# A change to a kernel

A Trainium2 kernel in Tile for eight cores. Each change is traced through the code before it is run; then its result is given, and at the end why.

## The inputs

From the reference program:

~~~python
kernel_name = 'mk_adaln_d1_jaxref_r8_5e3a0b'
~~~

The reference program's inputs, by name, type and shape, before any split over the cores:

~~~text
L0_attn_x: bfloat16 [4, 1024, 128]
L0_attn_W_q: bfloat16 [128, 128]
L0_attn_W_k: bfloat16 [128, 128]
L0_attn_W_v: bfloat16 [128, 128]
L0_attn_W_o: bfloat16 [128, 128]
L0_ffn_sg: bfloat16 [352, 128]
L0_ffn_su: bfloat16 [352, 128]
L0_ffn_sd: bfloat16 [128, 352]
L0_ffn_rg: bfloat16 [7, 352, 128]
L0_ffn_ru: bfloat16 [7, 352, 128]
L0_ffn_rd: bfloat16 [7, 128, 352]
L0_ffn_wr: bfloat16 [7, 128]
L0_ffn_rb: bfloat16 [7]
L0_c: bfloat16 [4, 128]
L0_wmod: bfloat16 [128, 768]
~~~

## The kernel

This version passes the check below.

~~~python
import numpy as np
import ml_dtypes
import concourse.bass as bass
import concourse.tile as tile
from concourse import mybir
BF = mybir.dt.bfloat16
F32 = mybir.dt.float32
I32 = mybir.dt.int32
U32 = mybir.dt.uint32
ALU = mybir.AluOpType
ACT = mybir.ActivationFunctionType
AX = mybir.AxisListType
NT = 22
I_DIM = 352
EPS = 1e-5
def input_shard_spec():
    return {
        "L0_attn_x": (("core_a", "core_b"), None, None),
        "L0_c": (("core_a", "core_b"), None),
    }
def _tables():
    bf = ml_dtypes.bfloat16
    d = 8
    inv = 10000.0 ** (-2.0 * np.arange(4, dtype=np.float64) / d)
    pos = np.arange(1024, dtype=np.float64)
    ang = pos[None, :] * inv[:, None]
    cos = np.cos(ang)
    sin = np.sin(ang)
    ck = np.zeros((128, 1024))
    sk = np.zeros((128, 1024))
    for p in range(128):
        i = (p % 8) // 2
        ck[p] = cos[i]
        sk[p] = -sin[i] if p % 2 == 0 else sin[i]
    tok = np.arange(1792)
    tok = tok // 128 * 128 + tok % 64 * 2 + tok % 128 // 64
    cp_, sp_ = ck[:, tok[:1024]], sk[:, tok[:1024]]
    ktab = np.concatenate([cp_[:, :512], sp_[:, :512], cp_[:, 512:], sp_[:, 512:]], axis=1).astype(bf)
    sc = 1.0 / np.sqrt(8.0)
    qtab = np.zeros((2, 128, 128 + 512 * 2))
    k = np.arange(128)[:, None]
    i = np.arange(64)[None, :]
    j = tok[None, :]
    kk = tok[:128, None]
    mrow = np.zeros((2, 128, 1792))
    for par in range(2):
        mrow[par] = np.where(j <= 2 * k + par + 768, 0.0, -1e30)
        qtab[par, :, 0:64] = np.where(kk <= 2 * i + par, 0.0, -30000.0)
        qtab[par, :, 64:128] = np.where(kk <= 2 * i + par, 1.0, 0.0)
        for g in range(2):
            sl = slice(512 * g + par, 512 * g + 512, 2)
            qtab[par, :, 128 + 512 * g : 384 + 512 * g] = ck[:, sl] * sc
            qtab[par, :, 384 + 512 * g : 640 + 512 * g] = sk[:, sl] * sc
    qtab = qtab.astype(bf)
    cst = np.zeros((128, 128 + 128 + 16 + 8))
    cst[:, 0:128] = np.eye(128)
    for p in range(128):
        cst[p ^ 1, 128 + p] = 1.0
        cst[p, 256 + p // 8] = 1.0
    cst[:, 272:280] = np.arange(8)[None, :]
    return ktab, qtab, cst.astype(bf), mrow.astype(bf)
def kernel(tc, ins, outs):
    nc = tc.nc
    out = outs[0]
    V, S, G, T = nc.vector, nc.scalar, nc.gpsimd, nc.tensor
    ktab_np, qtab_np, cst_np, mrow_np = _tables()
    mrow_d = nc.inline_tensor(mrow_np, name="mrow")
    ktab_d = nc.inline_tensor(ktab_np, name="ktab")
    qtab_d = nc.inline_tensor(qtab_np, name="qtab")
    cst_d = nc.inline_tensor(cst_np, name="cst")
    x_in = ins["L0_attn_x"]
    with (
        tc.sbuf_pool(name="const", bufs=1) as cp,
        tc.sbuf_pool(name="work", bufs=2) as wp,
        tc.sbuf_pool(name="pp", bufs=8) as pp,
        tc.psum_pool(name="acc", bufs=1) as ap,
        tc.psum_pool(name="aux", bufs=1) as xp,
        tc.tile_pool(name="dram", bufs=2, space=bass.MemoryType.DRAM) as dp,
    ):
        NOSYNC = mybir.DependencyInfo(mybir.DependencyClass.NoSync, mybir.DependencyReason.DATA)
        def after(a, b):
            tc.add_manual_dep(a.ins, b.ins.name, NOSYNC, reason="order")
        def aux(shape, dt=F32, name="aux"):
            return xp.tile(shape, dt, tag="aux", name=name)
        zz = cp.tile([128, 288], BF, name="zz")
        V.memset(zz[:], 0.0)
        hp_cm = tc.psum_pool(name="hp", bufs=6)
        hp = hp_cm.__enter__()
        def head(shape, dt=F32, name="head"):
            return hp.tile(shape, dt, tag="hp", name=name)
        wmt = head([128, 512], name="warm")
        def warm(n):
            for _ in range(n):
                T.matmul(wmt[:, 0:256], zz[:, 0:128], zz[:, 0:256], start=True, stop=True)
        with tc.manual_schedule(engines={mybir.EngineType.PE}):
            parp = T.snap(T.partition_id() % 2)
            warm(11)
        xt = cp.tile([128, 2, 2, 2, 128], BF, name="xt")
        xv = x_in[0, :, :].rearrange("(f k p j) d -> f k p j d", f=2, k=2, j=2)
        cst = cp.tile([128, 280], BF, name="cst")
        cT = cp.tile([128, 1], BF, name="cT")
        wmod = cp.tile([128, 768], BF, name="wmod")
        wnat = cp.tile([128, 4, 128], BF, name="wnat")
        ktab = cp.tile([128, 2, 2, 512], BF, name="ktab")
        qtab = cp.tile([128, 1152], BF, name="qtab")
        xq = cp.tile([128, 4, 128], BF, name="xq")
        gT = cp.tile([128, 1, NT * 128], BF, name="gT")
        uT = cp.tile([128, 1, NT * 128], BF, name="uT")
        dnat = cp.tile([128, NT * 128], BF, name="dnat")
        dsc = cp.tile([128, NT * 128], BF, name="dsc")
        dT = cp.tile([128, NT, 128], BF, name="dT")
        usp = cp.tile([128, 12, 128], BF, name="usp")
        wr = cp.tile([16, 128], BF, name="wr")
        rb = cp.tile([128, 8], BF, name="rb")
        epst = cp.tile([128, 1], F32, name="epst")
        V.memset(epst[:], EPS)
        V.memset(wr[:], 0.0)
        V.memset(rb[:], -1e30)
        sp = nc.sync
        S.preload_act_table_set("natural_log_exp_and_others")
        wn = ["L0_attn_W_q", "L0_attn_W_k", "L0_attn_W_v", "L0_attn_W_o"]
        ktv = ktab_d[:, :].rearrange("p (f c t) -> p f c t", f=2, c=2)
        sp.dma_start(out=xt[:, 0], in_=xv[0].rearrange("k p j d -> p k j d"))
        sp.dma_start(out=cT[:], in_=ins["L0_c"][:, :].rearrange("o d -> d o"))
        sp.dma_start(out=cst[:], in_=cst_d[:, :])
        sp.dma_start(out=wnat[:, 1, :], in_=ins[wn[1]][:, :])
        sp.dma_start(out=wmod[:, 0:256], in_=ins["L0_wmod"][:, 0:256])
        sp.dma_start(out=wnat[:, 0, :], in_=ins[wn[0]][:, :])
        sp.dma_start(out=ktab[:, 0, :, :], in_=ktv[:, 0, :, :])
        sp.dma_start(out=wnat[:, 2, :], in_=ins[wn[2]][:, :])
        apar = S.snap(S.partition_id() % 2)
        S.dma_start(out=qtab[:, 0:640], in_=qtab_d[bass.ds(apar, 1), :, 0:640].squeeze(0))
        pid = sp.partition_id()
        par = sp.snap(pid % 2)
        sp.dma_start(out=wmod[:, 256:768], in_=ins["L0_wmod"][:, 256:768])
        sp.dma_start(out=xt[:, 1], in_=xv[1].rearrange("k p j d -> p k j d"))
        sp.dma_start(out=ktab[:, 1, :, :], in_=ktv[:, 1, :, :])
        sp.dma_start(out=qtab[:, 640:1152], in_=qtab_d[bass.ds(par, 1), :, 640:1152].squeeze(0))
        sp.dma_start(out=wnat[:, 3, :], in_=ins[wn[3]][:, :])
        xqv = x_in[0, :, :].rearrange("(b p two) d -> two p b d", two=2, p=128)
        sp.dma_start(out=xq[:], in_=xqv[bass.ds(par, 1), :, :, :].squeeze(0))
        sp.dma_start(out=wr[0:7, :], in_=ins["L0_ffn_wr"][:, :])
        sp.dma_start(out=rb[:, 0:7], in_=ins["L0_ffn_rb"][:].unsqueeze(0).to_broadcast([128, 7]))
        sp.dma_start(out=dnat[:, 0:352], in_=ins["L0_ffn_sd"][:, :])
        sp.dma_start(
            out=dnat[:, 352:2816].rearrange("h (e i) -> h e i", e=7),
            in_=ins["L0_ffn_rd"][:, :, :].rearrange("e h i -> h e i"),
        )
        for t, s_, r_ in ((gT, "L0_ffn_sg", "L0_ffn_rg"), (uT, "L0_ffn_su", "L0_ffn_ru")):
            sp.dma_start_transpose(out=t[:, :, 0:352], in_=ins[s_][:, :])
            sp.dma_start_transpose(out=t[:, :, 352:2816], in_=ins[r_][:, :, :].rearrange("e i h -> (e i) h"))
        ident = cst[:, 0:128]
        perm = cst[:, 128:256]
        hmask = cst[:, 256:272]
        iota8 = cst[:, 272:280]
        mhalf = cp.tile([128, 4], F32, name="mhalf")
        G.memset(mhalf[:], -0.5)
        einv = cp.tile([128, 2], F32, name="einv")
        G.memset(einv[:], float(np.exp(-1.0)))
        hmf = cp.tile([128, 16], F32, name="hmf")
        G.tensor_copy(hmf[:], hmask)
        hmx = cp.tile([128, 16, 256], BF, name="hmx")
        G.tensor_copy(hmx[:], hmask.unsqueeze(2).to_broadcast([128, 16, 256]))
        maskd = qtab[:, 0:64]
        keep = qtab[:, 64:128]
        sg = cp.tile([128, 3], F32, name="sg")
        sc = cp.tile([128, 2], BF, name="sc")
        mod = cp.tile([128, 6], F32, name="mod")
        modc = cp.tile([128, 4], F32, name="modc")
        def mod_part(i0, i1):
            pm = aux([128, 512], name="pm")
            for i in range(i0, i1):
                T.matmul(pm[:, 2 * i : 2 * i + 2], wmod[:, i * 128 : i * 128 + 128], sc[:], start=True, stop=True)
            return pm
        def mod_sum(pm, i0, i1):
            V.tensor_reduce(mod[:, i0:i1], pm[:, 2 * i0 : 2 * i1].rearrange("p (i t) -> p i t", t=2), AX.X, ALU.add)
        pws = [ap.tile([128, 2, 128], BF, tag="acc", name="pw")] + [head([128, 2, 128], BF, name="pw") for _ in range(2)]
        wT = cp.tile([128, 5, 128], BF, name="wT")
        def wtrans(j):
            for i in range(1 if j == 2 else 2):
                T.transpose(pws[j][:, i, :], wnat[:, (1, 0, 2)[j], :], perm if i else ident)
        def wcopy(j):
            n = 1 if j == 2 else 2
            S.activation(wT[:, 2 * j : 2 * j + n, :], pws[j][:, 0:n, :], ACT.Copy)
        hT = cp.tile([128, 1024], BF, name="hT")
        kT = cp.tile([128, 1024], BF, name="kT")
        vau = cp.tile([128, 8, 16, 9], BF, name="vau")
        qm = cp.tile([128, 16, 2, 256], BF, name="qm")
        pz4 = [cp.tile([128, 4, 256], BF, name=f"pz4_{i}") for i in range(3)]
        pz16 = [cp.tile([128, 16, 128], BF, name=f"pz16_{i}") for i in range(2)]
        G.memset(vau[:], 1.0)
        for t in pz4 + pz16:
            G.memset(t[:, :, 0:64], 0.0)
        q3 = [cp.tile([128, 256], BF, name=f"q3_{hf}") for hf in range(2)]
        xh = [cp.tile([128, 4, 128], BF, name=f"xh_{hf}") for hf in range(2)]
        xf = [xt[:, hf].rearrange("p k j d -> p (k j) d") for hf in range(2)]
        mvs = [cp.tile([128, 4, 2], F32, name=f"mv_{hf}") for hf in range(2)]
        rss = [cp.tile([128, 4], F32, name=f"rs_{hf}") for hf in range(2)]
        def stats(hf):
            st = wp.tile([128, 4, 6], F32, name="st")
            for k in range(4):
                V.bn_stats(st[:, k, :], xf[hf][:, k, :])
            for k in range(4):
                V.bn_aggr(mvs[hf][:, k, :], st[:, k, :])
        def xhat(hf, k):
            V.tensor_scalar(xh[hf][:, k, :], xf[hf][:, k, :], mvs[hf][:, k, 0:1], rss[hf][:, k : k + 1], ALU.subtract, ALU.mult)
        def hT_out(hf, k):
            return hT[:, hf * 512 + k * 256 : hf * 512 + k * 256 + 256].rearrange("p (h j t) -> p j h t", h=2, j=2)
        def ptv(a):
            return a.rearrange("p j (h t) -> p j h t", h=2)
        def two(wi, rhs, pa_, pb_):
            T.matmul(pa_, wT[:, wi, :], rhs, start=True, stop=True)
            T.matmul(pb_, wT[:, wi + 1, :], rhs, start=True, stop=True)
        def rope(pa_, pb_, tc_, ts_, dst):
            t1 = wp.tile([128, 256], BF, name="t1")
            t2 = wp.tile([128, 256], BF, name="t2")
            V.tensor_tensor(t1[:], pa_, tc_, ALU.mult)
            V.tensor_tensor(t2[:], pb_, ts_, ALU.mult)
            return V.tensor_tensor(dst, t1[:], t2[:], ALU.add)
        def krhs(hf, k):
            c = hf * 512 + k * 256
            tb = ktab[:, hf, :, k * 256 : k * 256 + 256]
            return hT[:, c : c + 256], tb[:, 0, :], tb[:, 1, :], kT[:, c : c + 256]
        def qrhs(hf):
            o = 128 + 512 * hf
            return hT[:, hf * 512 : hf * 512 + 512].rearrange("p (k j t) -> p k j t", k=4, j=2)[:, :, bass.ds(parp, 1), :].squeeze(2), qtab[:, o : o + 256], qtab[:, o + 256 : o + 512], q3[hf][:]
        def kpart(hf, k):
            pb = aux([128, 2, 256], name="pk")
            r, tc_, ts_, dst = krhs(hf, k)
            two(0, r, pb[:, 0, :], pb[:, 1, :])
            rope(pb[:, 0, :], pb[:, 1, :], tc_, ts_, dst)
        def mask(hf, h, n=1, c=0, w=256):
            if n == 1:
                return V.tensor_scalar(qm[:, h, hf, :], q3[hf][:], hmask[:, h : h + 1], None, ALU.mult)
            return V.tensor_tensor(
                qm[:, h : h + n, hf, c : c + w],
                q3[hf][:, c : c + w].unsqueeze(1).to_broadcast([128, n, w]),
                hmx[:, h : h + n, 0:w],
                ALU.mult,
            )
        def vmm(hf):
            pv = aux([128, 4, 128], name="pv")
            for k in range(4):
                T.matmul(pv[:, k, :], hT[:, hf * 512 + k * 128 : hf * 512 + k * 128 + 128], wT[:, 4, :], start=True, stop=True)
            return vau[:, hf * 4 : hf * 4 + 4, :, 0:8], pv[:].rearrange("p k (h d) -> p k h d", d=8)
        def front0():
            stats(0)
            S.activation(sg[:, 0:1], cT[:], ACT.Exp, scale=-1.0)
            S.activation(sg[:, 1:2], sg[:, 0:1], ACT.Ln, bias=1.0)
            S.activation(sg[:, 2:3], sg[:, 1:2], ACT.Exp, scale=-1.0)
            V.tensor_tensor(sg[:, 0:1], sg[:, 2:3], cT[:], ALU.mult)
            V.tensor_copy(sc[:, 0:1], sg[:, 0:1])
            V.tensor_tensor(sc[:, 1:2], sg[:, 0:1], sc[:, 0:1], ALU.subtract)
            rr = wp.tile([128, 4], F32, name="rr")
            S.activation(rr[:], mvs[0][:, :, 1], ACT.Ln, bias=epst[:, 0:1])
            S.activation(rss[0][:], rr[:], ACT.Exp, scale=-0.5)
            wtrans(0)
            pm = mod_part(0, 2)
            mr = wp.tile([128, 1], F32, name="mr")
            V.scalar_tensor_tensor(mr[:], mvs[0][:, 3, 0:1], -1.0, rss[0][:, 3:4], ALU.mult, ALU.mult)
            S.activation(xh[0][:, 3, :], xf[0][:, 3, :], ACT.Identity, scale=rss[0][:, 3:4], bias=mr[:])
            wcopy(0)
            pts = [head([128, 2, 128], BF, name="pt")[:] for _ in range(2)]
            xhat(0, 0)
            mod_sum(pm, 0, 2)
            xhat(0, 1)
            V.tensor_scalar(modc[:, 0:1], mod[:, 1:2], 1.0, None, ALU.add)
            xhat(0, 2)
            for k in range(4):
                T.transpose(pts[k // 2][:, k % 2, :], xh[0][:, k, :], ident)
                if k == 1:
                    wtrans(1)
                    wcopy(1)
            V.tensor_scalar(hT_out(0, 0), ptv(pts[0]), modc[:, 0:1], mod[:, 0:1], ALU.mult, ALU.add)
            S.activation(hT_out(0, 1), ptv(pts[1]), ACT.Identity, scale=modc[:, 0:1], bias=mod[:, 0:1])
            warm(3)
            pk = [head([128, 256], name="pk")[:] for _ in range(4)]
            kr, kc, ks, kd = krhs(0, 0)
            two(0, kr, pk[0], pk[1])
            warm(1)
            qr, qc, qs, qd = qrhs(0)
            two(2, qr, pk[2], pk[3])
            t = [wp.tile([128, 256], BF, name=f"hr{i}", bufs=1) for i in range(4)]
            V.tensor_tensor(t[0][:], pk[0], kc, ALU.mult)
            wtrans(2)
            S.activation(t[1][:], pk[1], ACT.Copy)
            S.activation(t[3][:], pk[3], ACT.Copy)
            wcopy(2)
            dst, src = vmm(0)
            V.tensor_tensor(t[2][:], pk[2], qc, ALU.mult)
            V.tensor_tensor(t[1][:], t[1][:], ks, ALU.mult)
            V.tensor_tensor(t[3][:], t[3][:], qs, ALU.mult)
            V.tensor_tensor(kd, t[0][:], t[1][:], ALU.add)
            V.tensor_tensor(qd, t[2][:], t[3][:], ALU.add)
            S.activation(qm[:, 3, 0, :], q3[0][:], ACT.Copy, scale=hmf[:, 3:4])
            S.activation(dst, src, ACT.Copy)
            warm(4)
            for h in range(3):
                mask(0, h)
            for h in (4, 8, 12):
                mask(0, h, 4)
        def front1():
            stats(1)
            rr = wp.tile([128, 4], F32, name="rr")
            V.tensor_scalar_add(rr[:], mvs[1][:, :, 1], EPS)
            G.tensor_tensor(rss[1][:], rr[:], mhalf[:], ALU.pow)
            yield
            for k in range(4):
                xhat(1, k)
            yield
            ptb = aux([128, 4, 128], BF, name="pt")
            for k in range(4):
                T.transpose(ptb[:, k, :], xh[1][:, k, :], ident)
            for k in range(2):
                V.tensor_scalar(hT_out(1, k), ptv(ptb[:, 2 * k : 2 * k + 2, :]), modc[:, 0:1], mod[:, 0:1], ALU.mult, ALU.add)
            yield
            pb = aux([128, 2, 256], name="pk")
            r, tc_, ts_, dst = qrhs(1)
            two(2, r, pb[:, 0, :], pb[:, 1, :])
            rope(pb[:, 0, :], pb[:, 1, :], tc_, ts_, dst)
            yield
            for h in (0, 8):
                mask(1, h, 8, 0, 128)
            yield
            kpart(1, 0)
            yield
            dst, src = vmm(1)
            V.tensor_copy(dst, src)
            yield
            for h in (0, 8):
                mask(1, h, 8, 128, 128)
                yield
        cnt = {"z4": 0, "z16": 0}
        last_exp = [None]
        jobs = []
        for seg, (Q0, W, kts) in enumerate(((0, 256, (0, 1, 3, 2)), (256, 128, (0, 1, 2, 4, 5, 3)), (384, 128, (0, 1, 2, 3, 6, 7, 4, 5)))):
            for kt in kts:
                w = W - max(0, 64 * kt - Q0)
                nh = 2 * (512 // w)
                for h0 in range(0, 16, nh):
                    jobs.append((seg, Q0, W, kt, h0, nh, w))
        first = {seg: min(i for i, j in enumerate(jobs) if j[0] == seg) for seg in range(3)}
        accs = {}
        def post(ji):
            seg, Q0, W, kt, h0, nh, w = jobs[ji]
            return 64 * kt >= Q0 and (seg > 0 or w == 64)
        def score(ji):
            seg, Q0, W, kt, h0, nh, w = jobs[ji]
            nb = nh // 2
            g, qo = Q0 // 256, Q0 % 256
            scp = big([128, 2, 512], name="scp")
            diag = 64 * kt >= Q0 and not post(ji)
            bias = []
            for a in range(2 if diag else 0):
                bias.append(T.matmul(
                    scp[:, a, 0 : nb * w].rearrange("p (b c) -> p b c", b=nb)[:, :, 0:64],
                    ident,
                    maskd.unsqueeze(1).to_broadcast([128, nb, 64]),
                    start=True, stop=False, skip_group_check=True,
                ))
            for i in range(nh):
                mm = T.matmul(
                    scp[:, i // nb, (i % nb) * w : (i % nb) * w + w],
                    kT[:, kt * 128 : kt * 128 + 128],
                    qm[:, h0 + i, g, qo + W - w : qo + W],
                    start=not diag, stop=True, skip_group_check=diag,
                )
                if diag:
                    after(mm, bias[i // nb])
            return scp
        def expo(ji, scp):
            seg, Q0, W, kt, h0, nh, w = jobs[ji]
            nb = nh // 2
            odd = (W - w) % 128 == 64
            pad = 64 if odd else 0
            if odd:
                if nh == 4:
                    P = pz4[cnt["z4"] % 3]
                    cnt["z4"] += 1
                else:
                    P = pz16[cnt["z16"] % 2]
                    cnt["z16"] += 1
            else:
                P = pp.tile([128, nh, w], BF, tag="P", name="P")
            last_exp[0] = S.activation(
                P[:, :, pad : pad + w].rearrange("p (a b) c -> p a b c", a=2),
                scp[:, :, 0 : nb * w].rearrange("p a (b c) -> p a b c", b=nb),
                ACT.Exp,
            )
            return P
        def mask_post(ji, P):
            if post(ji):
                seg, Q0, W, kt, h0, nh, w = jobs[ji]
                pad = 64 if (W - w) % 128 == 64 else 0
                pd = P[:, :, pad : pad + 64]
                V.tensor_tensor(pd, pd, keep.unsqueeze(1).to_broadcast([128, nh, 64]), ALU.mult)
        def pv(ji, P):
            seg, Q0, W, kt, h0, nh, w = jobs[ji]
            nblk = W // 128
            if ji == first[seg]:
                accs[seg] = [ap.tile([128, 512], F32, tag="acc", name="acc"), None]
            acc, z0 = accs[seg]
            cb = (W - w) // 128 * 128
            for i in range(nh):
                for b in range(cb // 128, nblk):
                    a0 = b * 144 + (h0 + i) * 9
                    mm = T.matmul(
                        acc[:, a0 : a0 + 9],
                        P[:, i, 128 * b - cb : 128 * b - cb + 128],
                        vau[:, kt, h0 + i, :],
                        start=z0 is None, stop=False, skip_group_check=True,
                    )
                    if z0 is None:
                        accs[seg][1] = z0 = mm
                    else:
                        after(mm, z0)
        def attention(hooks):
            N = len(jobs)
            sc = {0: score(0), 1: score(1)}
            Ps = {}
            for ji in range(N + 1):
                if ji < N:
                    Ps[ji] = expo(ji, sc.pop(ji))
                    if ji + 2 < N:
                        sc[ji + 2] = score(ji + 2)
                for jo in sorted(Ps):
                    if jo <= ji - 1 - (2 * post(jo) or jo == first[jobs[jo][0]]) or (jo < ji and ji == N) or (jo < ji and jobs[ji][0] != jobs[jo][0]):
                        pv(jo, Ps.pop(jo))
                for h in hooks.get(ji, ()):
                    h()
                if ji < N:
                    mask_post(ji, Ps[ji])
        wrT = cp.tile([128, 8], F32, name="wrT")
        woT = cp.tile([128, 1, 128], BF, name="woT")
        identf = cp.tile([128, 128], F32, name="identf")
        wrbs = []
        def late_mod():
            mod_sum(mod_part(2, 6), 2, 6)
            G.tensor_scalar(modc[:, 1:2], mod[:, 4:5], 1.0, None, ALU.add)
            gs = cp.tile([128, 2], F32, name="gs")
            gg = cp.tile([128, 2], F32, name="gg")
            gv = mod[:].rearrange("p (a b) -> p a b", b=3)[:, :, 2]
            G.tensor_scalar(gs[:], gv, 0.0, 2.0, ALU.is_ge, ALU.mult)
            G.tensor_scalar(gs[:], gs[:], -1.0, None, ALU.add)
            G.tensor_tensor(gg[:], gs[:], gv, ALU.mult)
            G.tensor_scalar(gg[:], gg[:], 0.25, None, ALU.max)
            G.tensor_tensor(modc[:, 2:4], gg[:], gs[:], ALU.mult)
            wos = cp.tile([128, 128], BF, name="wos")
            G.tensor_scalar(wos[:], wnat[:, 3, :], modc[:, 2:3], None, ALU.mult)
            sp.dma_start_transpose(out=woT[:], in_=wos[:])
            G.tensor_copy(identf[:], ident)
            wrb = cp.tile([128, 1, 16], BF, name="wrb")
            sp.dma_start_transpose(out=wrb[:], in_=wr[:])
            wrbs.append(wrb)
        def late_u():
            G.memset(usp[:], 0.0)
            for i, (t, o) in enumerate(((2, 96), (5, 64), (8, 32), (13, 96), (16, 64), (19, 32))):
                G.tensor_copy(usp[:, 2 * i, 0:o], uT[:, 0, t * 128 : t * 128 + o])
                G.tensor_copy(usp[:, 2 * i + 1, o:128], uT[:, 0, t * 128 + o : t * 128 + 128])
        def late_d():
            V.tensor_copy(wrT[:], wrbs[0][:, 0, 0:8])
            V.tensor_scalar(dsc[:], dnat[:], modc[:, 3:4], None, ALU.mult)
            sp.dma_start_transpose(out=dT[:], in_=dsc[:])
        res = {}
        x1a = cp.tile([128, 4, 128], F32, name="x1a")
        h2a = cp.tile([128, 4, 128], BF, name="h2a")
        h2wa = cp.tile([128, 7, 4, 128], BF, name="h2wa")
        oa = cp.tile([128, 4, 16, 8], BF, name="oa")
        wall = cp.tile([128, 7, 384], BF, name="wall")
        wstr = cp.tile([128, 6, 512], BF, name="wstr")
        def norm(acc, u0, nb):
            av = acc[:, 0 : nb * 144].rearrange("p (b h e) -> p b h e", b=nb, e=9)
            rec = wp.tile([128, nb, 16], F32, name="rec")
            V.reciprocal(rec[:], av[:, :, :, 8])
            V.tensor_tensor(oa[:, u0 : u0 + nb], av[:, :, :, 0:8], rec[:].unsqueeze(3).to_broadcast([128, nb, 16, 8]), ALU.mult)
        def chain(u0, nb, late=False, dyn=False):
            bs = range(nb)
            us = bass.ds(u0, 1) if dyn else slice(u0, u0 + nb)
            o, x1, h2, h2w, xq_ = oa[:, us], x1a[:, us], h2a[:, us], h2wa[:, :, us], xq[:, us]
            po = aux([128, nb, 128], BF, name="po")
            for b in bs:
                T.transpose(po[:, b, :], o[:, b, :, :].rearrange("p h d -> p (h d)"), ident)
            oT = wp.tile([128, nb, 128], BF, name="oT")
            V.tensor_copy(oT[:], po[:])
            yield
            pa = aux([128, nb, 128], name="pa")
            for b in bs:
                T.matmul(pa[:, b, :], oT[:, b, :], woT[:, 0, :], start=True, stop=True)
            V.tensor_tensor(x1, pa[:], xq_, ALU.add)
            st = wp.tile([128, nb, 6], F32, name="st2")
            mv = wp.tile([128, nb, 2], F32, name="mv2")
            ve = wp.tile([128, nb], F32, name="ve2")
            for b in bs:
                V.bn_stats(st[:, b, :], x1[:, b, :])
            for b in bs:
                V.bn_aggr(mv[:, b, :], st[:, b, :])
            V.tensor_scalar_add(ve[:], mv[:, :, 1], EPS)
            y = wp.tile([128, nb], F32, name="y2")
            G.tensor_tensor(y[:], ve[:], mhalf[:, 0:nb], ALU.pow)
            yield
            xh = wp.tile([128, nb, 128], F32, name="xh2")
            for b in bs:
                V.tensor_scalar(xh[:, b, :], x1[:, b, :], mv[:, b, 0:1], y[:, b : b + 1], ALU.subtract, ALU.mult)
            yield
            p2 = aux([128, nb, 128], F32, name="p2")
            for b in bs:
                T.transpose(p2[:, b, :], xh[:, b, :], identf[:])
            h2f = wp.tile([128, nb, 128], F32, name="h2f")
            V.tensor_scalar(h2f[:], p2[:], modc[:, 1:2], mod[:, 3:4], ALU.mult, ALU.add)
            V.tensor_scalar(h2, p2[:], modc[:, 1:2], mod[:, 3:4], ALU.mult, ALU.add)
            yield
            pl = aux([128, nb, 8], name="pl")
            for b in bs:
                T.matmul(pl[:, b, :], h2f[:, b, :], wrT[:], start=True, stop=True)
            lg = wp.tile([128, nb, 8], F32, name="lg")
            V.tensor_tensor(lg[:], pl[:], rb[:].unsqueeze(1).to_broadcast([128, nb, 8]), ALU.add)
            m8 = wp.tile([128, nb, 8], F32, name="m8")
            i8 = wp.tile([128, nb, 8], U32, name="i8")
            for b in bs:
                V.max(m8[:, b, :], lg[:, b, :])
            dl = wp.tile([128, nb], F32, name="dl")
            V.tensor_tensor(dl[:], m8[:, :, 0], m8[:, :, 1], ALU.subtract)
            th = wp.tile([128, nb], F32, name="th")
            if not late:
                G.tensor_tensor(th[:], einv[:, 0:nb], dl[:], ALU.pow)
            for b in bs:
                V.max_index(i8[:, b, :], m8[:, b, :], lg[:, b, :])
            idf = wp.tile([128, nb, 2], F32, name="idf")
            V.tensor_copy(idf[:], i8[:, :, 0:2])
            yield
            ws = wp.tile([128, nb, 2], F32, name="ws")
            if not late:
                V.tensor_scalar_add(dl[:], th[:], 1.0)
                V.reciprocal(ws[:, :, 0], dl[:])
                V.tensor_tensor(ws[:, :, 1], ws[:, :, 0], th[:], ALU.mult)
            else:
                S.activation(th[:], dl[:], ACT.Tanh, scale=0.5)
                G.tensor_scalar(ws[:, :, 0], th[:], 0.5, 0.5, ALU.mult, ALU.add)
                G.tensor_scalar(ws[:, :, 1], th[:], -0.5, 0.5, ALU.mult, ALU.add)
            wa = wp.tile([128, nb, 8], F32, name="wa")
            wb = wp.tile([128, nb, 8], F32, name="wb")
            wt = wp.tile([128, nb, 8], BF, name="wt")
            E = G if late else V
            for b in bs:
                E.tensor_scalar(wa[:, b, :], iota8, idf[:, b, 0:1], ws[:, b, 0:1], ALU.is_equal, ALU.mult)
                E.tensor_scalar(wb[:, b, :], iota8, idf[:, b, 1:2], ws[:, b, 1:2], ALU.is_equal, ALU.mult)
            E.tensor_tensor(wt[:, :, 1:8], wa[:, :, 0:7], wb[:, :, 0:7], ALU.add)
            if not late:
                E.memset(wt[:, :, 0:1], 1.0)
                yield
                pw = aux([8, nb, 128], BF, name="pwt")
                for b in bs:
                    T.transpose(pw[:, b, :], wt[:, b, :], ident)
                wtT = wp.tile([8, nb * 128], BF, name="wtT")
                V.tensor_copy(wtT[:], pw[:].rearrange("e b t -> e (b t)"))
                dw = dp.tile([8, nb * 128], BF, name="dw")
                sp.dma_start(out=dw[:], in_=wtT[:])
                c0, n = (0, 128) if dyn else (u0 * 128, nb * 128)
                dst = wp.tile([128, 6, 128], BF, name="wtmp", bufs=1) if dyn else wstr
                if not dyn:
                    sp.dma_start(out=wall[:, :, c0 : c0 + n], in_=dw[1:8, :].unsqueeze(0).to_broadcast([128, 7, n]))
                for k, o_ in enumerate((96, 64, 32)):
                    for p0, p1, e in ((0, o_, k), (o_, 128, k + 1)):
                        sp.dma_start(
                            out=dst[p0:p1, k : k + 4 : 3, c0 : c0 + n],
                            in_=dw[e : e + 5 : 4, :].unsqueeze(0).to_broadcast([p1 - p0, 2, n]),
                        )
                if dyn:
                    V.tensor_copy(wstr[:].rearrange("p s (u t) -> p u s t", t=128)[:, us].squeeze(1), dst[:])
                else:
                    yield
                    for e0, e1 in ((0, 1), (1, 3), (3, 5), (5, 7)):
                        if e0 == 3:
                            yield
                        G.tensor_tensor(h2w[:, e0:e1], wall[:, e0:e1, c0 : c0 + n].rearrange("p e (b t) -> p e b t", b=nb), h2.unsqueeze(1).to_broadcast([128, e1 - e0, nb, 128]), ALU.mult)
            for e0 in range(0, 7 if late or dyn else 0, 8 // nb):
                yield
                ne = min(8 // nb, 7 - e0)
                pb = aux([128, 8 // nb, nb, 128], BF, name="pb")
                for e in range(ne):
                    for b in bs:
                        T.transpose(pb[:, e, b, :], wt[:, b, e0 + e + 1 : e0 + e + 2].to_broadcast([128, 128]), ident)
                V.tensor_tensor(
                    h2w[:, e0 : e0 + ne],
                    pb[:, 0:ne],
                    h2.unsqueeze(1).to_broadcast([128, ne, nb, 128]),
                    ALU.mult,
                )
            yield
        straddle = {t: i for i, t in enumerate((2, 5, 8, 13, 16, 19))}
        def up(dst, t, u0, n):
            nb = n // 128
            h2 = h2a[:, u0 : u0 + nb].rearrange("p b t -> p (b t)")
            h2w = h2wa[:, :, u0 : u0 + nb].rearrange("p e b t -> p e (b t)")
            e = t * 128 // I_DIM
            ps = [(e, uT[:, 0, t * 128 : t * 128 + 128])]
            if t in straddle and u0 < 3:
                ps = [(0, ps[0][1])]
            elif t in straddle:
                i = straddle[t]
                ps = [(e, usp[:, 2 * i, :]), (e + 1, usp[:, 2 * i + 1, :])]
            p = None
            for k, (e, w_) in enumerate(ps):
                r = h2 if e == 0 else h2w[:, e - 1, :]
                mm = T.matmul(dst, w_, r, start=(k == 0), stop=(k == len(ps) - 1))
                if p is not None:
                    after(mm, p)
                p = mm
        def gu(ts, u0, cols, ns):
            n = len(ts)
            ps = big([128, 2, n, cols], name="gu")
            h2 = h2a[:, u0 : u0 + cols // 128].rearrange("p b t -> p (b t)")
            for i, t in enumerate(ts):
                T.matmul(ps[:, 0, i, :], gT[:, 0, t * 128 : t * 128 + 128], h2, start=True, stop=True)
            for i, t in enumerate(ts):
                up(ps[:, 1, i, :], t, u0, cols)
            return ps
        def glu(ps, ts, u0, cols, ns, copy):
            n = len(ts)
            sl = wp.tile([128, n, cols], BF, tag="sl", name="sl", bufs=4)
            S.activation(sl[:], ps[:, 0], ACT.Silu)
            if ns:
                s0 = straddle[ts[0]]
                V.tensor_tensor(sl[:, 0:ns], sl[:, 0:ns], wstr[:, s0 : s0 + ns, u0 * 128 : u0 * 128 + cols], ALU.mult)
            hm = wp.tile([128, n, cols], BF, tag="hm", name="hm", bufs=5)
            src = ps[:, 1]
            if copy:
                ub = wp.tile([128, n, cols], BF, tag="ub", name="ub", bufs=3)
                S.activation(ub[:], src, ACT.Copy)
                src = ub[:]
            V.tensor_tensor(hm[:], src, sl[:], ALU.mult)
            return hm
        chunks = [(ts, 0, 256, 2 * (ts[0] in (2, 8, 16))) for ts in ((0,), (1, 3), (2, 5), (4, 6), (7, 9), (8, 13), (10, 11), (12, 14), (16, 19), (15, 17), (18, 20), (21,))]
        chunks += [(ts, 2, 128, ns) for ts, ns in (((0, 1, 3, 4), 0), ((2, 5, 8, 13), 4), ((6, 7, 9, 10), 0), ((16, 19, 11, 12), 2), ((14, 15, 17, 18), 0), ((20, 21), 0))]
        chunks += [(tuple(range(t, min(t + 4, NT))), 3, 128, 0) for t in range(0, NT, 4)]
        copies = {i for i, c in enumerate(chunks) if c[3]} | {6, 10, 14, 17, 19}
        pre = []
        def ffn(hooks):
            acc = ap.tile([128, 512], F32, tag="acc", name="dn")
            z = [None]
            hms = {}
            def down(i):
                ts, u, cols, ns = chunks[i]
                hm = hms.pop(i)
                for k, t in enumerate(ts):
                    for b in range(cols // 128):
                        a0 = (u + b) * 128
                        mm = T.matmul(acc[:, a0 : a0 + 128], hm[:, k, b * 128 : b * 128 + 128], dT[:, t, :], start=z[0] is None, stop=False, skip_group_check=True)
                        if z[0] is None:
                            z[0] = mm
                        else:
                            after(mm, z[0])
                if ts[-1] == NT - 1:
                    w = cols // 128
                    y = wp.tile([128, cols], BF, name=f"y{u}")
                    V.tensor_tensor(y[:], acc[:, u * 128 : u * 128 + cols], x1a[:, u : u + w].rearrange("p b d -> p (b d)"), ALU.add)
                    for b in range(w):
                        send(u + b, y[:, b * 128 : b * 128 + 128])
            for i, (ts, u, cols, ns) in enumerate(chunks):
                hms[i] = glu(pre[i], ts, u, cols, ns, i in copies)
                for h in hooks.get(i, ()):
                    h()
                if len(pre) < len(chunks):
                    pre.append(gu(*chunks[len(pre)]))
                for j in sorted(hms):
                    if j < i or (u < 3 and not ns):
                        down(j)
            down(len(chunks) - 1)
        ov = out[:, :, :].rearrange("b (q p two) d -> q p b two d", q=4, p=128, two=2)
        def send(q, y):
            ev = cp.tile([128, 8, 128], BF, name=f"every{q}")
            with tc.collective(replica_groups=[list(range(8))], shared_outs=[ev[:]], sems=1) as cc:
                (recv,) = cc.sems
                cc.remote_dma_broadcast_einops(ev[:], y, remote_sem=recv, repeat="R p d -> S p R d")
                cc.wait_inc(recv, 16, acquire=[ev[:]])
            nc.sync.dma_start(out=ov[q], in_=ev[:].rearrange("p (b two) d -> p b two d", two=2))
        ENG = {mybir.EngineType.PE, mybir.EngineType.Activation}
        ENG = ENG | {mybir.EngineType.DVE}
        DV = {mybir.EngineType.DVE, mybir.EngineType.Pool}
        m1 = tc.manual_schedule(engines=(ENG - DV) | {mybir.EngineType.Pool})
        m1.__enter__()
        m2 = tc.manual_schedule(engines=ENG | DV)
        m2.__enter__()
        front0()
        f1 = front1()
        def step():
            next(f1, None)
        hp_cm.__exit__(None, None, None)
        sc_pool_cm = tc.psum_pool(name="scp", bufs=3, reuse_waits="tile")
        bp = sc_pool_cm.__enter__()
        def big(shape, dt=F32, name="big"):
            return bp.tile(shape, dt, tag="big", name=name)
        def drain(gen):
            for _ in gen or ():
                pass
        flag = cp.tile([1, 1], I32, name="flag")
        onesf = cp.tile([16, 1], F32, name="onesf")
        G.memset(onesf[:], 1.0)
        sq = cp.tile([128, 1536], BF, name="sq")
        def squares():
            V.tensor_tensor(sq[:, 0:256], q3[0][:], q3[0][:], ALU.mult)
            V.tensor_tensor(sq[:, 256:512], q3[1][:], q3[1][:], ALU.mult)
            V.tensor_tensor(sq[:, 512:1024], kT[:, 0:512], kT[:, 0:512], ALU.mult)
        def squares2():
            V.tensor_tensor(sq[:, 1024:1536], kT[:, 512:1024], kT[:, 512:1024], ALU.mult)
        def guard():
            ps = aux([128, 12, 16], name="ps")
            for i in range(12):
                T.matmul(ps[:, i, :], sq[:, i * 128 : i * 128 + 128], hmask, start=True, stop=True)
            nm = cp.tile([128, 2, 16], F32, name="nmx")
            pv = ps[:].rearrange("p t h -> p h t")
            V.tensor_reduce(nm[:, 0, :], pv[:, :, 0:4], AX.X, ALU.max)
            V.tensor_reduce(nm[:, 1, :], pv[:, :, 4:12], AX.X, ALU.max)
            yield
            pt = aux([16, 2, 128], name="pnt")
            for i in range(2):
                T.transpose(pt[:, i, :], nm[:, i, :], identf[:])
            mq = cp.tile([16, 4], F32, name="mq")
            V.tensor_reduce(mq[:, 0:2], pt[:], AX.X, ALU.max)
            V.tensor_tensor(mq[:, 2:3], mq[:, 0:1], mq[:, 1:2], ALU.mult)
            V.tensor_scalar(mq[:, 3:4], mq[:, 2:3], 75.0 * 75.0, None, ALU.is_le)
            yield
            pc = aux([1, 1], name="pc")
            T.matmul(pc[:], mq[:, 3:4], onesf[:], start=True, stop=True)
            V.tensor_copy(flag[:], pc[:])
        gd = guard()
        def slow():
            bm = wp.tile([128, 1792], BF, name="bm", bufs=1)
            sp.dma_start(out=bm[:], in_=mrow_d[bass.ds(par, 1)].squeeze(0))
            qf = qm[:].rearrange("p h g c -> p (h g c)")
            with tc.For_i(0, 4) as u:
                with tc.For_i(0, 16) as h:
                    off = h * 512 + u * 128
                    ss = wp.tile([128, 1024], F32, name="ss", bufs=1)
                    for c in (0, 512):
                        sc_ = aux([128, 512], name="ssc")
                        T.matmul(sc_[:], qf[:, bass.ds(off, 128)], kT[:, c : c + 512], start=True, stop=True)
                        V.tensor_tensor(ss[:, c : c + 512], sc_[:], bm[:, bass.ds(768 + c - u * 256, 512)], ALU.add)
                    nm = wp.tile([128, 2], F32, name="nm", bufs=1)
                    V.tensor_reduce(nm[:, 0:1], ss[:], AX.X, ALU.max)
                    V.tensor_scalar(nm[:, 1:2], nm[:, 0:1], -1.0, None, ALU.mult)
                    pr = wp.tile([128, 1024], BF, name="pr", bufs=1)
                    S.activation(pr[:], ss[:], ACT.Exp, bias=nm[:, 1:2])
                    pt = aux([128, 1024], BF, name="spt")
                    for c in range(0, 1024, 128):
                        T.transpose(pt[:, c : c + 128], pr[:, c : c + 128], ident)
                    pts = wp.tile([128, 1024], BF, name="pts", bufs=1)
                    V.tensor_copy(pts[:], pt[:])
                    so = aux([128, 9], name="so")
                    for kt in range(8):
                        T.matmul(so[:], pts[:, kt * 128 : kt * 128 + 128], vau[:, kt, bass.ds(h, 1), :].squeeze(1), start=(kt == 0), stop=(kt == 7))
                    V.reciprocal(nm[:, 0:1], so[:, 8:9])
                    V.tensor_scalar(oa[:, bass.ds(u, 1), bass.ds(h, 1), :].rearrange("p a b d -> p (a b d)"), so[:, 0:8], nm[:, 0:1], None, ALU.mult)
                drain(chain(u, 1, dyn=True))
        ch = {}
        def start(seg, u0, nb):
            norm(accs[seg][0], u0, nb)
            if seg < 2:
                ch[seg] = chain(u0, nb)
        def c0():
            next(ch[0], None)
        def c1():
            next(ch[1], None)
        def gs():
            next(gd, None)
        okv = []
        def fpre():
            pre.append(gu(*chunks[len(pre)]))
        def c2():
            next(ch[2], None)
        def load():
            okv.append(nc.values_load(flag[0:1, 0:1]))
        b1, b2, N = first[1], first[2], len(jobs)
        hooks = {
            0: [step],
            1: [lambda: kpart(0, 1)],
            2: [late_mod],
            3: [step],
            4: [step],
            5: [step],
            6: [step],
            7: [step, late_u],
            8: [squares],
            9: [step],
            b1: [lambda: start(0, 0, 2)],
            b1 + 1: [late_d],
            b1 + 2: [c0],
            b1 + 3: [c0, step],
            b1 + 4: [lambda: kpart(1, 1)],
            b1 + 6: [c0, step],
            b1 + 8: [c0],
            b1 + 10: [c0, squares2],
            b2: [lambda: start(1, 2, 1)],
            b2 + 1: [c0],
            b2 + 2: [c1],
            b2 + 3: [c0],
            b2 + 4: [c1],
            b2 + 5: [gs],
            b2 + 6: [c0, c1],
            b2 + 7: [gs],
            b2 + 8: [c1],
            b2 + 10: [gs],
            b2 + 11: [c1],
            b2 + 13: [c1, load, c0, fpre],
            N: [lambda: start(2, 3, 1), c1, fpre, fpre],
        }
        attention(hooks)
        drain(ch[0])
        drain(f1)
        drain(gd)
        m2.__exit__(None, None, None)
        with tc.If(okv[0] < 16):
            slow()
        ch[2] = chain(3, 1, late=True)
        ffn({1: [c2], 3: [c2], 5: [c1, c1], 6: [c2], 7: [c2], 9: [c2], 11: [c2], 13: [c2]})
        drain(ch[1])
        drain(ch[2])
        m1.__exit__(None, None, None)
        sc_pool_cm.__exit__(None, None, None)
~~~

## The check

Each version is built for the chip and then run in the instruction-level simulator with its race detector on. The run must end, and the outputs must be finite and agree with the reference within bounds. A version can fail by a data race, a semaphore race, a deadlock, NaN or inf, wrong values, a read of memory that it has not written, or a refusal by the build. The simulator fills memory that was never written with NaN and refuses most reads of bytes that still belong to an earlier tile. Tile gives a tile its slot at its first write; tiles of one tag take their slots in the order in which the code first writes them, while other ready work may be reordered; a deadlock over slots is found when the kernel is built. The race detector takes semaphore waits and drains, with what follows from them, as order. Queue order serves between TensorE's matmuls and transposes, except in the row-tile case below; on another engine it does not order a compute instruction's write after an earlier compute instruction's read, whatever the distance. It also counts as data races, when nothing orders them, two engines on one PSUM bank and 32-partition quadrant, reads included; two matmuls from different row tiles of one tiling mode into one bank and quadrant; and two Pool instructions in which different Q7 cores both read or both write the same 16 partitions, the cores being counted from each operand's start partition. A wait on an engine's compute instruction covers its earlier compute instructions. Most reads of SBUF or PSUM bytes last written under another tensor's name are refused, padding included.

## Change 1, to the kernel above

~~~diff
--- before.py
+++ after.py
@@ -608,7 +608,7 @@
                 p = mm
         def gu(ts, u0, cols, ns):
             n = len(ts)
-            ps = big([128, 2, n, cols], name="gu")
+            ps = (aux if ts == (0,) else big)([128, 2, n, cols], name="gu")
             h2 = h2a[:, u0 : u0 + cols // 128].rearrange("p b t -> p (b t)")
             for i, t in enumerate(ts):
                 T.matmul(ps[:, 0, i, :], gT[:, 0, t * 128 : t * 128 + 128], h2, start=True, stop=True)
@@ -630,11 +630,11 @@
                 src = ub[:]
             V.tensor_tensor(hm[:], src, sl[:], ALU.mult)
             return hm
-        chunks = [(ts, 0, 256, 2 * (ts[0] in (2, 8, 16))) for ts in ((0,), (1, 3), (2, 5), (4, 6), (7, 9), (8, 13), (10, 11), (12, 14), (16, 19), (15, 17), (18, 20), (21,))]
+        chunks = [(ts, 0, 256, 2 * (ts in ((2, 5), (8, 13), (16, 19)))) for ts in ((0,), (1,), (3, 4), (2, 5), (6, 7), (9, 10), (8, 13), (11, 12), (14, 15), (16, 19), (17, 18), (20, 21))]
         chunks += [(ts, 2, 128, ns) for ts, ns in (((0, 1, 3, 4), 0), ((2, 5, 8, 13), 4), ((6, 7, 9, 10), 0), ((16, 19, 11, 12), 2), ((14, 15, 17, 18), 0), ((20, 21), 0))]
         chunks += [(tuple(range(t, min(t + 4, NT))), 3, 128, 0) for t in range(0, NT, 4)]
-        copies = {i for i, c in enumerate(chunks) if c[3]} | {6, 10, 14, 17, 19}
-        pre = []
+        copies = {i for i, c in enumerate(chunks) if c[3]} | {1, 7, 10, 14, 17, 19}
+        pre = {}
         def ffn(hooks):
             acc = ap.tile([128, 512], F32, tag="acc", name="dn")
             z = [None]
@@ -661,7 +661,7 @@
                 for h in hooks.get(i, ()):
                     h()
                 if len(pre) < len(chunks):
-                    pre.append(gu(*chunks[len(pre)]))
+                    fpre(len(pre))
                 for j in sorted(hms):
                     if j < i or (u < 3 and not ns):
                         down(j)
@@ -764,8 +764,8 @@
         def gs():
             next(gd, None)
         okv = []
-        def fpre():
-            pre.append(gu(*chunks[len(pre)]))
+        def fpre(i):
+            pre[i] = gu(*chunks[i])
         def c2():
             next(ch[2], None)
         def load():
@@ -801,8 +801,8 @@
             b2 + 8: [c1],
             b2 + 10: [gs],
             b2 + 11: [c1],
-            b2 + 13: [c1, load, c0, fpre],
-            N: [lambda: start(2, 3, 1), c1, fpre, fpre],
+            b2 + 13: [c1, load, c0, lambda: fpre(1)],
+            N: [lambda: start(2, 3, 1), c1, lambda: fpre(2), lambda: fpre(0), lambda: fpre(3)],
         }
         attention(hooks)
         drain(ch[0])
~~~

### Trace

1. Hunks in order.
 - `gu`: the tile of a chunk with `ts == (0,)` moves from tag `big` (pool `scp`, 3 slots of two banks) to tag `aux` (pool `xp`, `bufs=1`, one bank).
 - `chunks`: the first twelve tuples are regrouped; `ns` is now decided by membership.
 - `copies`: 6 is replaced by 1 and 7.
 - `pre`: becomes a dict.
 - `ffn`: appends by `fpre(len(pre))`.
 - `fpre`: takes an index.
 - Hooks: job b2+13 now does chunk 1; N does chunks 2, 0, 3 after `c1`.

2. Does the regrouping still cover every tile once? The u=0 tuples give 0; 1; 3,4; 2,5; 6,7; 9,10; 8,13; 11,12; 14,15; 16,19; 17,18; 20,21, which is all 22. The straddles are 2, 5, 8, 13, 16, 19, and they sit in the three tuples named by the membership test, with `ns` = 2 each. `s0 = straddle[ts[0]]` gives 0, 2, 4, and the pairs (2,5), (8,13), (16,19) have the consecutive indices 0/1, 2/3, 4/5. Among the u=0 chunks, `ts[-1] == NT - 1` still holds only at (20,21), chunk 11, the last one. The numbers are right.

3. Which chunks take the aux bank? Only the tuple `(0,)` equals; (0,1,3,4) and (0,1,2,3) do not. The shape is [128, 2, 1, 256] in F32, 512 values, 2 KiB per partition, exactly one bank. The two matmul outputs are 256 columns each, with `start=True, stop=True`, in disjoint columns of the bank. Nothing accumulates across them, so clearing the written bits harms nothing (the Trainium skill's PSUM page: bits are cleared, not data). Size and flags are legal.

4. Dict use: `len(pre)` is 4 after hook N, with keys 1, 2, 0, 3. The loop in `ffn` then adds 4, 5 and so on, and `pre[i]` finds each key before `glu`. `fpre` is defined before `ffn` is called. No missing key.

5. Are the inputs of the early chunks ready? Chunk 1 is t=1: e = 128//352 = 0, so it reads `h2a[:, 0:2]`, written in the fourth segment of `ch[0]`. Chunk 2 is t=3,4: e = 384//352 = 1 and 512//352 = 1, so it reads `h2w` index 0. That is written after the seventh yield region of `ch[0]`. Calls of `c0` are at b1+2, 3, 6, 8, 10 and b2+1, 3, 6, 13, nine in all, and `ch[0]` has nine yields for nb=2, so all of `h2w` is issued before hook N. Chunk 3, (2,5), takes `ps = [(0, ...)]` because u0 < 3. The reads follow their writers.

6. Slots of `big`. Segment 2 has 15 jobs: kt 7 has w=64, nh=16 and one job; the other seven kt have two each. So b2+13 is N-2, and no score is issued there since ji+2 = N. In the loop `if ji + 2 < N` is false. At that hook at most the score of job N-1 is live, plus job N-2's being read. Chunk 1 takes one slot; at N chunks 2 and 3 take the others after the exponentials have read theirs. Three tiles, three slots.

7. At i=0 of `ffn`, `fpre(4)` needs a fourth `big` slot while 1, 2, 3 hold all three; is this a cycle? The slot of chunk 1 is freed by `glu(pre[1])`, which is Silu, Copy and a DVE multiply. These need chunk 1's matmuls, issued before, and slots of `sl` (4), `ub` (3) and `hm` (5), which are free. Neither the Act queue nor DVE waits there on the PE instructions after `fpre(4)`: `down(0)` needs `hms[0]`, and nothing in `glu(1)` needs `down(0)`. PE stalls longer, but no ring closes.

8. Now the life of the aux tile. It is first written by `lambda: fpre(0)` at N, after `c1`. That `c1` is the seventh of `ch[1]` (b2+2, 4, 6, 8, 11, 13, N), whose segment writes `pwt` and copies it out with `V.tensor_copy(wtT[:], ...)`. So the bank is free for chunk 0. Its readers are in `glu`: `S.activation(sl[:], ps[:, 0], ACT.Silu)` and the DVE multiply (chunk 0 is not in `copies`). Both are traced only at `hms[0] = glu(pre[0], ...)` inside `ffn`.

9. What takes tag `aux` between these two places? `drain(ch[0])`: nine calls were made, so only the end remains. `drain(f1)`: nine steps (0, 3, 4, 5, 6, 7, 9, b1+3, b1+6) for nine yields, nothing left. `drain(gd)`: three `gs` calls have ended it. None of them writes aux.

10. Next is `with tc.If(okv[0] < 16): slow()`. Its body opens with `sc_ = aux([128, 512], name="ssc")` and a matmul into it, then `spt`, `so`, and the aux tiles of `chain(u, 1, dyn=True)`. The body is traced and built whether or not the flag would take it at run time. `xp` has `bufs=1`, and tiles of a tag are first written in code order, so `ssc` must wait for the release of chunk 0's tile, which depends on all accessors, including the Silu in `ffn`.

11. Could that Silu be moved ahead of the If? `m1` holds PE, Activation and Pool in code order until after `ffn`. On Activation, `slow` has `S.activation(pr[:], ss[:], ACT.Exp, ...)`, which stands before the Silu and depends on `ss`, which depends on the matmul into `ssc`. Moreover an If is scheduled as one unit, whose instructions do not interleave with those outside it. So: `ssc` waits for the aux slot; the slot waits for Silu and multiply of chunk 0; Silu waits on its queue behind the Exp and the If block; the Exp waits for `ssc`. This is a closed ring.

12. Was the ring there before? Earlier the three prefetched tiles lay in `big`, and `slow` writes no `big` tile; aux was empty at the If, since each chain segment reads its aux tile before its yield. The change is what brings a live aux tile across the branch.

13. Remaining places: inside `ffn`, `ch[2]` first writes aux at hook 1, after `glu(0)` and its readers, so it would be well ordered. `late=True` does not alter that. The copy set moves which engine evacuates. No value fault found.

14. Weighing: the indices, shapes and tile coverage hold, and step 7 closes. The one fault is the single aux slot held by chunk 0 across the If whose body needs it, on every schedule because the Activation and PE orders are fixed. The forecast is a deadlock over slots, found when the kernel is built and before any run.

Verdict before the run: it deadlocks (chance of passing: 4 in 100).

### Result

The version deadlocked.

~~~text
concourse.bass_interp.DeadlockException: Deadlock detected!
Tile ssc_1397 (needed by I-1369, BassTileConditionalBlock from kernel.py::812) is waiting for a slot of tag 'aux' of pool 'aux' (bufs=1); all of that tag's slots are held by gu_1360.
If the tiles on a line above must be live at the same time, raise bufs= for their tag or give some of them another tag.
Core 0, ins I-1502, InstActivation from kernel.py::621 deadlocked waiting for instruction I-1369, BassTileConditionalBlock from kernel.py::812 to start in instruction I-1502
Core 0, ins I-1504, InstTensorTensor from kernel.py::631 deadlocked waiting for instruction I-1502, InstActivation from kernel.py::621 to complete in instruction I-1504
Core 0, ins I-1506, InstMatmult from kernel.py::614 deadlocked waiting for instruction I-1451, InstTensorScalarPtr from kernel.py::510 to complete in instruction I-1506
Core 0, ins I-1506, InstMatmult from kernel.py::614 deadlocked waiting for instruction I-1369, BassTileConditionalBlock from kernel.py::812 to start in instruction I-1506
Core 0, ins I-1507, InstMatmult from kernel.py::614 deadlocked waiting for instruction I-1451, InstTensorScalarPtr from kernel.py::510 to complete in instruction I-1507
Core 0, ins I-1507, InstMatmult from kernel.py::614 deadlocked waiting for instruction I-1506, InstMatmult from kernel.py::614 to start in instruction I-1507
Core 0, ins I-1508, InstMatmult from kernel.py::605 deadlocked waiting for instruction I-1499, InstTensorTensor from kernel.py::583 to complete in instruction I-1508
Core 0, ins I-1508, InstMatmult from kernel.py::605 deadlocked waiting for instruction I-1506, InstMatmult from kernel.py::614 to start in instruction I-1508
Core 0, ins I-1508, InstMatmult from kernel.py::605 deadlocked waiting for instruction I-1507, InstMatmult from kernel.py::614 to start in instruction I-1508
Core 0, ins I-1509, InstMatmult from kernel.py::605 deadlo
~~~

## Trying a fix

Steps 10 and 11 found this: `ssc_1397`, needed by If block I-1369, waits for the `aux` slot held by `gu_1360`, whose Silu I-1502 waits for I-1369. Chunk 0 needs a bank unused by `slow`; tag `acc` is free from `norm` until `down(0)`, preserving the prefetch.

~~~diff
--- before.py
+++ after.py
@@ -609,5 +609,5 @@
         def gu(ts, u0, cols, ns):
             n = len(ts)
-            ps = (aux if ts == (0,) else big)([128, 2, n, cols], name="gu")
+            ps = ap.tile([128, 2, n, cols], F32, tag="acc", name="gu") if ts == (0,) else big([128, 2, n, cols], name="gu")
             h2 = h2a[:, u0 : u0 + cols // 128].rearrange("p b t -> p (b t)")
             for i, t in enumerate(ts):
~~~

Chunk 0 fills exactly one bank, first written after `norm` reads the last attention accumulator. `dn` is first written by `down(0)`, which follows chunk 0's Silu and multiply, so the new use of `acc` closes no ring. `slow` never takes that tag. The `big` prefetch waits on `glu(i + 1)`, whose inputs precede it. The remaining risk is a fault in the deeper prefetch that the deadlock hid; none appears in the recount. Chance of passing: 90 in 100.

The patched version passed the check.

The run confirms that the patch cures the fault, and that step 7's request for `fpre(4)` closes no ring; nothing ran on a chip. Four prefetched chunks remain, but chunk 0's matmuls now wait for segment 2's `norm`, and `fpre(3)` queues behind them. Still to mend, in the passing kernel too: if `slow` is taken, it rewrites `h2a` after the prefetched matmuls have read it.

## Why change 1 failed

The deciding rule is the single slot of tag `aux`, with an If scheduled as one unit, and the Activation order fixed by `m1`, which keeps chunk 0's Silu behind that If. The first comes from `bufs=1` in the code and the second from the way conditionals are scheduled; the message bears out both. In the passing kernel the prefetched tiles lay in `big`, which `slow` never writes, and `aux` was empty at the If.

On a chip. The build stops while the instructions are being ordered, so no program exists and nothing reaches a chip.

The trace in hindsight. The forecast was right, and steps 8 to 11 decided it.

Step 10 is wrong in a detail: the body of `slow` opens with the load of `bm`, and `ssc` is only its first `aux` tile; the ring is unchanged by that. Recounted and holding: the seventh `c1` in step 8, and the nine calls of `c0` and nine steps of `front1` in step 9.

The first result could not test step 7, because the build stopped first. The patched version does test it: it still asks for chunk 4 at i=0 while chunks 1, 2 and 3 hold the three `big` slots, and it passed. No step rested on left-out lines.

To carry over. When a prefetched tile moves to another tag, check every first write of that tag between its write and its last reader, including those inside a conditional that is expected not to be taken.
